# Row offsets for the last sample pair: base table on GpSimd, index arithmetic on VectorE, and the semaphore counts around them

A Trainium2 kernel in raw Bass, reviewed for correctness before it was run.

## The reference

~~~python
import numpy as np
import jax
import jax.numpy as jnp
def _softmax(x, axis=-1):
    return jax.nn.softmax(x, axis=axis)
def _gelu(x):
    return jax.nn.gelu(x, approximate=True)
def _silu(x):
    return jax.nn.silu(x)
def _sigmoid(x):
    return jax.nn.sigmoid(x)
def _layernorm(x, axis=-1, eps=1e-05):
    m = jnp.mean(x, axis=axis, keepdims=True)
    v = jnp.var(x, axis=axis, keepdims=True)
    return (x - m) / jnp.sqrt(v + eps)
def _scatter_add(tgt, idx, src, axis=0):
    return tgt.at[idx].add(src)
def _segment_sum(src, seg, n):
    return jax.ops.segment_sum(src, seg, n)
kernel_name = 'mk_rec_standalone_d1_rec_r8_3bae86'
def setup_inputs(seed: int=0):
    np.random.seed(seed)
    _w = jnp.asarray
    def _rec_inputs():
        import jax
        import jax.numpy as jnp
        _rk = jax.random.key(seed)
        r_dense_features = -0.00338568 + 1.0005 * jax.random.normal(jax.random.fold_in(_rk, 1), (2048, 13), jnp.float32)
        r_sparse_features = jnp.stack([jax.random.randint(jax.random.fold_in(jax.random.fold_in(_rk, 2), 0), (2048,), 2, 12500, jnp.int32), jax.random.randint(jax.random.fold_in(jax.random.fold_in(_rk, 2), 1), (2048,), 1, 99999, jnp.int32), jax.random.randint(jax.random.fold_in(jax.random.fold_in(_rk, 2), 2), (2048,), 0, 12500, jnp.int32), jax.random.randint(jax.random.fold_in(jax.random.fold_in(_rk, 2), 3), (2048,), 5, 12500, jnp.int32), jax.random.randint(jax.random.fold_in(jax.random.fold_in(_rk, 2), 4), (2048,), 20, 99993, jnp.int32), jax.random.randint(jax.random.fold_in(jax.random.fold_in(_rk, 2), 5), (2048,), 0, 99993, jnp.int32), jax.random.randint(jax.random.fold_in(jax.random.fold_in(_rk, 2), 6), (2048,), 2, 99999, jnp.int32), jax.random.randint(jax.random.fold_in(jax.random.fold_in(_rk, 2), 7), (2048,), 2, 99995, jnp.int32), jax.random.randint(jax.random.fold_in(jax.random.fold_in(_rk, 2), 8), (2048,), 0, 99999, jnp.int32), jax.random.randint(jax.random.fold_in(jax.random.fold_in(_rk, 2), 9), (2048,), 2, 99986, jnp.int32), jax.random.randint(jax.random.fold_in(jax.random.fold_in(_rk, 2), 10), (2048,), 4, 99999, jnp.int32), jax.random.randint(jax.random.fold_in(jax.random.fold_in(_rk, 2), 11), (2048,), 15, 99999, jnp.int32), jax.random.randint(jax.random.fold_in(jax.random.fold_in(_rk, 2), 12), (2048,), 0, 99989, jnp.int32), jax.random.randint(jax.random.fold_in(jax.random.fold_in(_rk, 2), 13), (2048,), 5, 99990, jnp.int32), jax.random.randint(jax.random.fold_in(jax.random.fold_in(_rk, 2), 14), (2048,), 2, 99996, jnp.int32), jax.random.randint(jax.random.fold_in(jax.random.fold_in(_rk, 2), 15), (2048,), 3, 99994, jnp.int32), jax.random.randint(jax.random.fold_in(jax.random.fold_in(_rk, 2), 16), (2048,), 0, 99998, jnp.int32), jax.random.randint(jax.random.fold_in(jax.random.fold_in(_rk, 2), 17), (2048,), 13, 99998, jnp.int32), jax.random.randint(jax.random.fold_in(jax.random.fold_in(_rk, 2), 18), (2048,), 10, 12498, jnp.int32), jax.random.randint(jax.random.fold_in(jax.random.fold_in(_rk, 2), 19), (2048,), 0, 99999, jnp.int32), jax.random.randint(jax.random.fold_in(jax.random.fold_in(_rk, 2), 20), (2048,), 0, 99995, jnp.int32), jax.random.randint(jax.random.fold_in(jax.random.fold_in(_rk, 2), 21), (2048,), 1, 99998, jnp.int32), jax.random.randint(jax.random.fold_in(jax.random.fold_in(_rk, 2), 22), (2048,), 1, 99997, jnp.int32), jax.random.randint(jax.random.fold_in(jax.random.fold_in(_rk, 2), 23), (2048,), 2, 99989, jnp.int32), jax.random.randint(jax.random.fold_in(jax.random.fold_in(_rk, 2), 24), (2048,), 6, 12500, jnp.int32), jax.random.randint(jax.random.fold_in(jax.random.fold_in(_rk, 2), 25), (2048,), 2, 99995, jnp.int32)], axis=1)
        return (r_dense_features, r_sparse_features)
    r_dense_features, r_sparse_features = _rec_inputs()
    def _L0_rec_setup():
        import jax, jax.numpy as jnp
        import numpy as np
        B = 2048
        NUM_DENSE = 13
        NUM_SPARSE = 26
        VOCAB = 12500
        EMB = 64
        MLP_DIMS = [512, 256, 64]
        TOP_OUT = 256
        TRIU_I, TRIU_J = np.triu_indices(NUM_SPARSE, k=1)
        key = jax.random.key(seed)
        ks = jax.random.split(key, 12)
        inp = {}
        inp['dense_features'] = jax.random.normal(ks[0], (B, NUM_DENSE), dtype=jnp.float32)
        inp['sparse_features'] = jax.random.randint(ks[1], (B, NUM_SPARSE), 0, VOCAB, dtype=jnp.int64)
        inp['tables'] = jax.random.normal(ks[2], (NUM_SPARSE, VOCAB, EMB), dtype=jnp.float32) * 0.01
        dims = [NUM_DENSE] + MLP_DIMS
        for li in range(3):
            fan_in = dims[li]
            inp[f'W{li}'] = jax.random.normal(ks[3 + li], (dims[li], dims[li + 1]), dtype=jnp.float32) / np.sqrt(fan_in)
            inp[f'b{li}'] = jnp.zeros((dims[li + 1],), dtype=jnp.float32)
        top_in = MLP_DIMS[-1] + NUM_SPARSE * (NUM_SPARSE - 1) // 2
        inp['Wt'] = jax.random.normal(ks[6], (top_in, TOP_OUT), dtype=jnp.float32) / np.sqrt(top_in)
        inp['bt'] = jnp.zeros((TOP_OUT,), dtype=jnp.float32)
        return inp
    _L0_rec_all = _L0_rec_setup()
    _L0_rec_in = {k: v for k, v in _L0_rec_all.items() if k in ('tables', 'W0', 'b0', 'W1', 'b1', 'W2', 'b2', 'Wt', 'bt')}
    del _L0_rec_all
    return {'r_dense_features': r_dense_features, 'r_sparse_features': r_sparse_features, 'L0_rec_tables': _L0_rec_in['tables'], 'L0_rec_W0': _L0_rec_in['W0'], 'L0_rec_b0': _L0_rec_in['b0'], 'L0_rec_W1': _L0_rec_in['W1'], 'L0_rec_b1': _L0_rec_in['b1'], 'L0_rec_W2': _L0_rec_in['W2'], 'L0_rec_b2': _L0_rec_in['b2'], 'L0_rec_Wt': _L0_rec_in['Wt'], 'L0_rec_bt': _L0_rec_in['bt']}
def reference(r_dense_features, r_sparse_features, L0_rec_tables, L0_rec_W0, L0_rec_b0, L0_rec_W1, L0_rec_b1, L0_rec_W2, L0_rec_b2, L0_rec_Wt, L0_rec_bt):
    import jax
    import jax.numpy as jnp
    def _L0_rec_ref(dense_features, sparse_features, tables, W0, b0, W1, b1, W2, b2, Wt, bt):
        import jax, jax.numpy as jnp
        import numpy as np
        B = 2048
        NUM_DENSE = 13
        NUM_SPARSE = 26
        VOCAB = 12500
        EMB = 64
        MLP_DIMS = [512, 256, 64]
        TOP_OUT = 256
        TRIU_I, TRIU_J = np.triu_indices(NUM_SPARSE, k=1)
        x = jax.nn.relu(dense_features @ W0 + b0)
        x = jax.nn.relu(x @ W1 + b1)
        dense_out = jax.nn.relu(x @ W2 + b2)
        emb = jax.vmap(lambda t, idx: t[idx], in_axes=(0, 1), out_axes=1)(tables, sparse_features)
        gram = jnp.einsum('bid,bjd->bij', emb, emb)
        interact = gram[:, TRIU_I, TRIU_J]
        features = jnp.concatenate([dense_out, interact], axis=1)
        return features @ Wt + bt
    y = _L0_rec_ref(r_dense_features, r_sparse_features, L0_rec_tables, L0_rec_W0, L0_rec_b0, L0_rec_W1, L0_rec_b1, L0_rec_W2, L0_rec_b2, L0_rec_Wt, L0_rec_bt)
    return y
_drawn_inputs = setup_inputs
def setup_inputs(seed=0):
    import zlib
    import numpy as np
    out = dict(_drawn_inputs(seed))
    spreads = {'L0_rec_b0': (0.0, 0.1),
     'L0_rec_b1': (0.0, 0.1),
     'L0_rec_b2': (0.0, 0.1),
     'L0_rec_bt': (0.0, 0.1)}
    factors = {'L0_rec_tables': 8.0}
    for name, (base, spread) in spreads.items():
        noise = np.random.default_rng([zlib.crc32(name.encode()), seed]).standard_normal(out[name].shape)
        drawn = base * np.exp(spread * noise) if base else spread * noise
        out[name] = jnp.asarray(drawn.astype(out[name].dtype))
    for name, factor in factors.items():
        out[name] = (out[name] * factor).astype(out[name].dtype)
    return out
~~~

## The kernel before

This version failed with a data race:

~~~text
RaceCondition: Serialization hazard (Pool instruction with Q7 core 0 writing SBUF partitions 32-47 then Pool instruction with Q7 core 2 writing SBUF partitions 32-47): the earlier instruction is Pool instruction #7 and engine Pool is only synchronized with Pool instructions through #4 when the current instruction issues; two Q7 cores both reading, or both writing, the same 16 SBUF partitions at the same time can corrupt data and hang the Pool engine (seen on trn2 hardware). Make the Pool engine wait for the earlier instruction's completion before it issues the current one.
Earlier instruction:
I-3590 :  PL Iota out=[dt.int32@last_base_set+384:[[12, 32], [1, 12]]] pattern=[[25000, 12]] base=12500 channel_multiplier=0  update:S[base_ready]++1
Current instruction:
I-3593 :  PL Iota out=[dt.int32@field_base_set:[[13, 64], [1, 13]]] pattern=[[25000, 13]] base=0 channel_multiplier=0  update:S[base_ready]++1
~~~

~~~python
import concourse.bass as bass
from concourse import mybir
from contextlib import ExitStack
def bass_dlrm_forward(
    nc: bass.Bass,
    dense: bass.AP,
    sparse: bass.AP,
    tables: bass.AP,
    w0: bass.AP,
    b0: bass.AP,
    w1: bass.AP,
    b1: bass.AP,
    w2: bass.AP,
    b2: bass.AP,
    wt: bass.AP,
    bt: bass.AP,
    out: bass.AP,
):
    fp32 = mybir.dt.float32
    i32 = mybir.dt.int32
    u32 = mybir.dt.uint32
    ALU = mybir.AluOpType
    ACT = mybir.ActivationFunctionType
    P = 128
    B, ND = dense.shape
    F = sparse.shape[1]
    VOCAB, EMB = tables.shape[1], tables.shape[2]
    H0, H1, H2 = w0.shape[1], w1.shape[1], w2.shape[1]
    NO = wt.shape[1]
    US = 64
    NU = B // US
    NP = NU // 2
    PR = 3
    ROUNDS = NP // 2
    RS = 4 * US
    NK = F // 2
    FP = 32
    SQ = P // FP
    NG = US // SQ
    HG = NG // 2
    NS = F // SQ + 1
    CHUNKS = [range(0, 4), range(4, 8), range(8, 12), range(12, NK)]
    LAST = len(CHUNKS) - 1
    BY_HAND = [2, 4, 5, 7, 9, 10, 12, 14, 15]
    HAND_K = NK - 1
    LOADED = 32
    ROW = EMB * 4
    LAST_PAIR = NP - 1
    LK = 2 * HAND_K // SQ
    HS = US // 2
    LAST_CHUNKS = [(0, 0, 4), (0, 4, LK), None, (1, 0, 4), (1, 4, 5), (1, 5, LK)]
    HALF_DONE = [3, 6]
    SPARE = [4, 3, 5]
    def gathered(m, c):
        return 2 * len([k for k in CHUNKS[c] if k != HAND_K or m not in BY_HAND])
    def all_gathered(m, c):
        return 16 * sum(gathered(i, c) for i in range(m % PR, m + 1, PR))
    def col(t, g):
        return SQ * t + g - 2
    def first_slot(g):
        return 0 if col(0, g) > 0 else 1
    sparse_v = sparse.rearrange("(h s t) f -> s h t f", h=2, t=NP)
    out_v = out.rearrange("(m t) o -> m t o", t=NP)
    dense_v = dense.rearrange("(m t) d -> m t d", t=NP)
    tables_v = tables.rearrange("f v e -> (f v) e")
    tables_bytes = tables.rearrange("f v e -> (f v e)").bitcast(mybir.dt.uint8)
    ctx = ExitStack()
    with ctx:
        def sb(name, shape, dt=fp32):
            return ctx.enter_context(nc.sbuf_tensor(name, shape, dt))
        def pb(name, shape, dt=fp32):
            return ctx.enter_context(nc.psum_tensor(name, shape, dt))
        def sem(name):
            return ctx.enter_context(nc.semaphore(name))
        ident = sb("ident", [P, P])
        raw_idx = sb("raw_idx", [P, 2, NP, F], i32)
        wrap = sb("wrap", [P, NU, NK])
        capped = sb("capped", [P, NU, NK])
        wrapped = sb("wrapped", [P, NU, NK])
        field_base = sb("field_base", [P, 1, NK], i32)
        by_hand = sb("by_hand", [P, len(BY_HAND), 2, EMB])
        hand_raw = sb("hand_raw", [NU, US, 2], i32)
        hand_wrap = sb("hand_wrap", [NU, US, 2])
        hand_capped = sb("hand_capped", [NU, US, 2])
        hand_wrapped = sb("hand_wrapped", [NU, US, 2])
        hand_row = sb("hand_row", [NU, US, 2])
        hand_off = sb("hand_off", [NU, 2 * US], u32)
        row_idx = sb("row_idx", [P, NU, NK], u32)
        last_raw = sb("last_raw", [P, 4, F], i32)
        last_wrap = sb("last_wrap", [P, 4, LK])
        last_capped = sb("last_capped", [P, 4, LK])
        last_wrapped = sb("last_wrapped", [P, 4, LK])
        last_base = sb("last_base", [P, 1, 2 * LK], i32)
        last_idx = sb("last_idx", [P, 4, LK], u32)
        emb = sb("emb", [P, PR, NK, 2, EMB])
        embT = sb("embT", [P, 2, US, FP])
        gram = sb("gram", [P, 2, NS, P])
        x_sb = sb("x_sb", [P, NP, ND])
        xT = sb("xT", [ND, NP, P])
        w0_sb = sb("w0_sb", [ND, H0])
        w1_sb = sb("w1_sb", [P, H0 // P, H1])
        w2_sb = sb("w2_sb", [P, H1 // P, H2])
        b0_sb = sb("b0_sb", [P, H0 // P])
        b1_sb = sb("b1_sb", [P, H1 // P])
        b2_sb = sb("b2_sb", [H2, 1])
        wd_sb = sb("wd_sb", [H2 + 1, NO])
        w_tri = sb("w_tri", [FP, F - 1, NO])
        w_gram = sb("w_gram", [P, NS, NO])
        h0 = sb("h0", [P, H0 // P, RS])
        h1 = sb("h1", [P, H1 // P, RS])
        h2 = sb("h2", [H2 + 1, ROUNDS, RS])
        out_sb = sb("out_sb", [P, 2, NO])
        rowsT_ps = [pb(f"rowsT_ps_{i}", [P, 4, 2, US]) for i in range(2)]
        gram_ps = pb("gram_ps", [P, 2, HG, P])
        mlp_ps = [pb(f"mlp_ps{i}", [P, 512]) for i in range(2)]
        zeros_set = sem("zeros_set")
        ident_ready = sem("ident_ready")
        base_ready = sem("base_ready")
        idx_in = [sem("idx_in_first"), sem("idx_in_rest")]
        idx_step = sem("idx_step")
        idx_ready = sem("idx_ready")
        later_ready = sem("later_ready")
        last_idx_in = sem("last_idx_in")
        last_idx_ready = sem("last_idx_ready")
        last_rows_in = [sem(f"last_rows_in_{i}") for i in range(len(LAST_CHUNKS))]
        last_rowsT_in_psum = sem("last_rowsT_in_psum")
        last_embT_ready = sem("last_embT_ready")
        hand_idx_in = sem("hand_idx_in")
        hand_idx_step = sem("hand_idx_step")
        hand_idx_ready = sem("hand_idx_ready")
        by_hand_in = [[sem(f"by_hand_in_{i}_{u}") for u in range(2)] for i in range(len(BY_HAND))]
        tri_zeroed = sem("tri_zeroed")
        consts_set = sem("consts_set")
        x_in = sem("x_in")
        xT_in_psum = sem("xT_in_psum")
        xT_ready = sem("xT_ready")
        mlp_w_in = sem("mlp_w_in")
        tri_in = sem("tri_in")
        w_top_in = sem("w_top_in")
        rows_in = [[sem(f"rows_in_{j}_{c}") for c in range(len(CHUNKS))] for j in range(PR)]
        rowsT_in_psum = [sem(f"rowsT_in_psum_{c}") for c in range(len(CHUNKS))]
        embT_ready = [sem(f"embT_ready_{c}") for c in range(len(CHUNKS))]
        gram_in_psum = sem("gram_in_psum")
        gram_ready = sem("gram_ready")
        gram_tail_dve = sem("gram_tail_dve")
        gram_tail_act = sem("gram_tail_act")
        l0_in_psum = sem("l0_in_psum")
        l1_in_psum = sem("l1_in_psum")
        l2_in_psum = sem("l2_in_psum")
        h0_ready = sem("h0_ready")
        h1_ready = sem("h1_ready")
        h2_ready = sem("h2_ready")
        top_in_psum = [sem(f"top_in_psum_{q}") for q in range(2)]
        out_ready = [sem(f"out_ready_{q}") for q in range(2)]
        stored = [sem(f"stored_{q}") for q in range(2)]
        FIRST = 4
        PARTS = [(0, FIRST), (FIRST, NU)]
        def tri_row(i):
            return H2 + i * (F - 1) - i * (i - 1) // 2
        def rowsT_evac(copy, c, m):
            ks = CHUNKS[c]
            return copy(embT[:, m % 2, :, 0:F].rearrange("p s (k x) -> p k x s", x=2)[:, ks.start:ks.stop],
                        rowsT_ps[c % 2][:, 0:len(ks)])
        BLOCKS = [(s, g) for s in range(SQ) for g in range(SQ)]
        DVE_BLOCKS, ACT_BLOCKS = BLOCKS[:8], BLOCKS[8:]
        def last_rowsT_evac(copy, i):
            if LAST_CHUNKS[i] is None:
                return copy(embT[:, LAST_PAIR % 2, :, 2 * HAND_K:F].rearrange("p s x -> p x s"),
                            rowsT_ps[i % 2][:, 0, :, :])
            half, k0, k1 = LAST_CHUNKS[i]
            return copy(embT[:, LAST_PAIR % 2, half * HS:(half + 1) * HS, SQ * k0:SQ * k1].rearrange(
                            "p s (k x) -> p k x s", x=SQ),
                        rowsT_ps[i % 2][:, 0:k1 - k0].rearrange("p k y (x s) -> p k (y x) s", s=HS))
        def gram_evac(copy, blocks, m, half):
            by_quad = gram[:, m % 2, :, :].rearrange("p t (u a s) -> p t u a s", u=2, s=SQ)
            for s, g in blocks:
                t0 = first_slot(g)
                src = s * (F - 1) + col(t0, g) - 1
                last = copy(
                    by_quad[FP * g:FP * (g + 1), t0:NS, :, half * HG:(half + 1) * HG, s],
                    gram_ps[FP * s:FP * (s + 1), :, :, src:src + SQ * (NS - t0 - 1) + 1:SQ].rearrange(
                        "p u a t -> p t u a"))
            return last
        def fetch_rows(eng, u, m, first, stop):
            i, at = BY_HAND.index(m), u * NP + m
            for c0 in range(first, stop, LOADED):
                _, offs = nc.values_load_multi_w_load_instructions(
                    hand_off[at:at + 1, c0:c0 + LOADED], engines=[eng.engine], min_val=0,
                    max_val=(F * VOCAB - 1) * ROW,
                    skip_runtime_bounds_check_because="DVE has clamped the rows to their tables")
                for c, off in enumerate(offs, c0):
                    row = c % 2 * US + c // 2
                    eng.dma_start(by_hand[row:row + 1, i, u, :].bitcast(mybir.dt.uint8),
                                  tables_bytes[bass.ds(off, ROW)].rearrange("(a e) -> a e", a=1)
                                  ).then_inc(by_hand_in[i][u], 16)
        def wait_if_any(eng, semaphore, count):
            if not isinstance(count, int) or count > 0:
                eng.wait_ge(semaphore, count)
        block = ctx.enter_context(nc.Block())
        @block.sync
        def _(sp):
            sp.dma_start(raw_idx[0:US, :, 0:2, :], sparse_v[:, :, 0:2, :]).then_inc(idx_in[0], 16)
            for x in range(2):
                sp.dma_start(raw_idx[x * US:(x + 1) * US, :, 2:NP, :], sparse_v[:, :, 2:NP, :]).then_inc(
                    idx_in[1], 16)
            for h in range(2):
                sp.dma_start(hand_raw[h * NP:(h + 1) * NP, :, :], sparse_v[:, h, :, 2 * HAND_K:2 * HAND_K + 2].rearrange(
                    "s t x -> t s x")).then_inc(hand_idx_in, 16)
            sp.dma_start(w1_sb[:, :, :], w1.rearrange("(c p) n -> p c n", p=P)).then_inc(mlp_w_in, 16)
            sp.dma_start(w2_sb[:, :, :], w2.rearrange("(c p) n -> p c n", p=P)).then_inc(mlp_w_in, 16)
            sp.dma_start(wd_sb[0:H2, :], wt[0:H2, :]).then_inc(w_top_in, 16)
            sp.dma_start(wd_sb[H2:H2 + 1, :], bt.rearrange("(a n) -> a n", a=1)).then_inc(w_top_in, 16)
            sp.wait_ge(hand_idx_ready, 1)
            fetch_rows(sp, 0, BY_HAND[0], 0, P)
            sp.wait_ge(tri_zeroed, 1)
            for i in range(F - 1):
                n = F - 1 - i
                sp.dma_start(w_tri[i:i + 1, i:F - 1, :],
                             wt[tri_row(i):tri_row(i) + n, :].rearrange("(a j) n -> a j n", a=1)).then_inc(tri_in, 16)
            sp.wait_ge(tri_in, 16 * (F - 1))
            for g in range(SQ):
                t0 = first_slot(g)
                sp.dma_start(w_gram[FP * g:FP * (g + 1), t0:NS, :],
                             w_tri[:, col(t0, g) - 1:F - 1:SQ, :]).then_inc(w_top_in, 16)
            for m in BY_HAND[1:]:
                fetch_rows(sp, 0, m, 0, P)
            for q in range(2):
                sp.wait_ge(stored[q], 16 * ROUNDS)
        @block.gpsimd
        def _(pool):
            for x in range(SQ):
                nc.gpsimd.iota(last_base[x * HS:(x + 1) * HS, 0, :], pattern=[[2 * VOCAB, 2 * LK]],
                               base=x * VOCAB, channel_multiplier=0).then_inc(base_ready, 1)
            for x in range(2):
                nc.gpsimd.iota(field_base[x * US:(x + 1) * US, 0, :], pattern=[[2 * VOCAB, NK]],
                               base=x * VOCAB, channel_multiplier=0).then_inc(base_ready, 1)
            pool.wait_ge(base_ready, 6)
            pool.wait_ge(zeros_set, 1)
            nc.gpsimd.affine_select(out=ident[:, :], in_=ident[:, :], pattern=[[-1, P]], base=0,
                                    channel_multiplier=1, compare_op=ALU.not_equal, fill=1.0).then_inc(ident_ready, 1)
            def gather(m):
                wait_if_any(pool, rowsT_in_psum[LAST], m + 1 - PR)
                if m == FIRST // 2:
                    pool.wait_ge(later_ready, 1)
                nc.gpsimd.nop(nofuse=True)
                for c, ks in enumerate(CHUNKS):
                    for k in ks:
                        if k == HAND_K and m in BY_HAND:
                            continue
                        for u in range(2):
                            nc.gpsimd.indirect_dma_start(
                                emb[:, m % PR, k, u, :], None, tables_v[:, :],
                                bass.IndirectOffsetOnAxis(ap=row_idx[:, 2 * m + u, k:k + 1], axis=0),
                            ).then_inc(rows_in[m % PR][c], 16)
            pool.wait_ge(idx_ready, 1)
            for m in range(LAST_PAIR):
                gather(m)
            pool.wait_ge(rowsT_in_psum[LAST], LAST_PAIR + 1 - PR)
            pool.wait_ge(last_idx_ready, 1)
            nc.gpsimd.nop(nofuse=True)
            for i, chunk in enumerate(LAST_CHUNKS):
                if chunk is None:
                    continue
                half, k0, k1 = chunk
                for k in range(k0, k1):
                    for u in range(2):
                        nc.gpsimd.indirect_dma_start(
                            emb[:, LAST_PAIR % PR, half * LK + k, u, :], None, tables_v[:, :],
                            bass.IndirectOffsetOnAxis(ap=last_idx[:, half * 2 + u, k:k + 1], axis=0),
                        ).then_inc(last_rows_in[i], 16)
        @block.vector
        def _(dve):
            nc.vector.memset(ident[:, :], 0.0).then_inc(zeros_set, 1)
            nc.vector.memset(w_gram[:, 0, :], 0.0)
            steps = [0]
            for part, (u0, u1) in enumerate(PARTS):
                dve.wait_ge(idx_in[part], 32)
                halves = [(slice(x * US, (x + 1) * US),
                           raw_idx[x * US:(x + 1) * US, :, u0 // 2:u1 // 2, x:F:2].rearrange("s h t k -> s t h k"))
                          for x in range(2)]
                def by_unit(buf, rows):
                    return buf[rows, u0:u1, :].rearrange("s (t h) k -> s t h k", h=2)
                for rows, raw in halves:
                    nc.vector.tensor_scalar(by_unit(wrap, rows), raw, 0.0, float(VOCAB), ALU.is_lt, ALU.mult)
                    last = nc.vector.tensor_scalar(by_unit(capped, rows), raw, float(VOCAB - 1), None, ALU.min)
                last.then_inc(idx_step, 1)
                dve.wait_ge(idx_step, 2 * part + 1)
                nc.vector.tensor_tensor(wrapped[:, u0:u1, :], capped[:, u0:u1, :], wrap[:, u0:u1, :],
                                        ALU.add).then_inc(idx_step, 1)
                dve.wait_ge(idx_step, 2 * part + 2)
                if part == 0:
                    dve.wait_ge(base_ready, 6)
                dst = row_idx[:, u0:u1, :]
                nc.vector.scalar_tensor_tensor(
                    out=dst, in0=wrapped[:, u0:u1, :], scalar=0.0,
                    in1=field_base[:, :, :].to_broadcast([P, u1 - u0, NK]), op0=ALU.max,
                    op1=ALU.add).then_inc(idx_ready if part == 0 else later_ready, 1)
            dve.wait_ge(hand_idx_in, 32)
            nc.vector.tensor_scalar(hand_wrap[:, :, :], hand_raw[:, :, :], 0.0, float(VOCAB), ALU.is_lt, ALU.mult)
            nc.vector.tensor_scalar(hand_capped[:, :, :], hand_raw[:, :, :], float(VOCAB - 1), None,
                                    ALU.min).then_inc(hand_idx_step, 1)
            dve.wait_ge(hand_idx_step, 1)
            nc.vector.tensor_tensor(hand_wrapped[:, :, :], hand_capped[:, :, :], hand_wrap[:, :, :],
                                    ALU.add).then_inc(hand_idx_step, 1)
            dve.wait_ge(hand_idx_step, 2)
            for x in range(2):
                last = nc.vector.tensor_scalar(hand_row[:, :, x], hand_wrapped[:, :, x], 0.0,
                                               float((2 * HAND_K + x) * VOCAB), ALU.max, ALU.add)
            last.then_inc(hand_idx_step, 1)
            dve.wait_ge(hand_idx_step, 3)
            nc.vector.tensor_scalar(hand_off[:, :], hand_row[:, :, :].rearrange("n s x -> n (s x)"), float(ROW),
                                    None, ALU.mult).then_inc(hand_idx_ready, 1)
            nc.vector.memset(embT[:, :, :, F:FP], 0.0)
            nc.vector.memset(gram[:, :, 0, :], 0.0)
            nc.vector.memset(h2[H2:H2 + 1, :, :], 1.0).then_inc(consts_set, 1)
            nc.vector.memset(w_tri[:, :, :], 0.0).then_inc(tri_zeroed, 1)
            dve.wait_ge(consts_set, 1)
            def embT_evac(m):
                wait_if_any(dve, gram_in_psum, (m - 1) * 2)
                for c in range(len(CHUNKS)):
                    dve.wait_ge(rowsT_in_psum[c], m + 1)
                    rowsT_evac(nc.vector.tensor_copy, c, m).then_inc(embT_ready[c], 1)
            def gram_blocks(m, half):
                wait_if_any(dve, top_in_psum[m % 2], m // 2)
                dve.wait_ge(gram_in_psum, 2 * m + half + 1)
                if m < LAST_PAIR:
                    gram_evac(nc.vector.tensor_copy, BLOCKS, m, half).then_inc(gram_ready, 1)
                else:
                    gram_evac(nc.vector.tensor_copy, DVE_BLOCKS, m, half).then_inc(gram_tail_dve, 1)
            def relu(out, in_, bias):
                return nc.vector.tensor_scalar(out, in_, bias, 0.0, ALU.add, ALU.max)
            def l0_evac(r):
                for half in range(2):
                    dve.wait_ge(l0_in_psum, r * 2 + half + 1)
                    for m in range(2):
                        c = 2 * half + m
                        last = relu(h0[:, c, :], mlp_ps[half][:, m * RS:(m + 1) * RS], b0_sb[:, c:c + 1])
                last.then_inc(h0_ready, 1)
            def l1_evac(r):
                dve.wait_ge(l1_in_psum, r + 1)
                for m in range(2):
                    last = relu(h1[:, m, :], mlp_ps[0][:, m * RS:(m + 1) * RS], b1_sb[:, m:m + 1])
                last.then_inc(h1_ready, 1)
            def l2_evac(r):
                dve.wait_ge(l2_in_psum, r + 1)
                relu(h2[0:H2, r, :], mlp_ps[1][0:H2, 0:RS], b2_sb[:, 0:1]).then_inc(h2_ready, 1)
            def out_evac(m):
                q = m % 2
                dve.wait_ge(top_in_psum[q], m // 2 + 1)
                wait_if_any(dve, stored[q], m // 2 * 16)
                nc.vector.tensor_copy(out_sb[:, q, :], mlp_ps[q][:, 0:NO]).then_inc(out_ready[q], 1)
            def mlp_evac(r):
                l0_evac(r)
                l1_evac(r)
                l2_evac(r)
            def last_index():
                dve.wait_ge(last_idx_in, 128)
                for x in range(SQ):
                    rows, raw = slice(x * HS, (x + 1) * HS), last_raw[x * HS:(x + 1) * HS, :, x:SQ * LK:SQ]
                    nc.vector.tensor_scalar(last_wrap[rows], raw, 0.0, float(VOCAB), ALU.is_lt, ALU.mult)
                    last = nc.vector.tensor_scalar(last_capped[rows], raw, float(VOCAB - 1), None, ALU.min)
                last.then_inc(hand_idx_step, 1)
                dve.wait_ge(hand_idx_step, 4)
                nc.vector.tensor_tensor(last_wrapped[:, :, :], last_capped[:, :, :], last_wrap[:, :, :],
                                        ALU.add).then_inc(hand_idx_step, 1)
                dve.wait_ge(hand_idx_step, 5)
                nc.vector.scalar_tensor_tensor(
                    out=last_idx[:, :, :], in0=last_wrapped[:, :, :], scalar=0.0,
                    in1=last_base[:, :, 0::2].to_broadcast([P, 4, LK]), op0=ALU.max, op1=ALU.add).then_inc(last_idx_ready, 1)
            dve.wait_ge(mlp_w_in, 96)
            mlp_evac(0)
            for m in range(LAST_PAIR):
                embT_evac(m)
                gram_blocks(m, 0)
                if m > 0:
                    out_evac(m - 1)
                gram_blocks(m, 1)
                if m + 1 < ROUNDS:
                    mlp_evac(m + 1)
                if m == 1:
                    last_index()
            dve.wait_ge(gram_in_psum, (LAST_PAIR - 1) * 2)
            for i in range(HALF_DONE[0]):
                dve.wait_ge(last_rowsT_in_psum, i + 1)
                last_rowsT_evac(nc.vector.tensor_copy, i).then_inc(last_embT_ready, 1)
            out_evac(LAST_PAIR - 1)
            gram_blocks(LAST_PAIR, 0)
            for i in range(HALF_DONE[0], HALF_DONE[1]):
                dve.wait_ge(last_rowsT_in_psum, i + 1)
                last_rowsT_evac(nc.vector.tensor_copy, i).then_inc(last_embT_ready, 1)
            gram_blocks(LAST_PAIR, 1)
            out_evac(LAST_PAIR)
        @block.scalar
        def _(act):
            act.dma_start(raw_idx[US:P, :, 0:2, :], sparse_v[:, :, 0:2, :]).then_inc(idx_in[0], 16)
            act.dma_start(x_sb[:, :, :], dense_v).then_inc(x_in, 16)
            act.dma_start(w0_sb[:, :], w0).then_inc(mlp_w_in, 16)
            with nc.allow_non_contiguous_dma(reason="bias columns"):
                act.dma_start(b0_sb[:, :], b0.rearrange("(c p) -> p c", p=P)).then_inc(mlp_w_in, 16)
                act.dma_start(b1_sb[:, :], b1.rearrange("(c p) -> p c", p=P)).then_inc(mlp_w_in, 16)
                act.dma_start(b2_sb[:, :], b2.rearrange("(p c) -> p c", c=1)).then_inc(mlp_w_in, 16)
            for x in range(SQ):
                for a in range(2):
                    act.dma_start(last_raw[x * HS:(x + 1) * HS, 2 * a:2 * a + 2, :],
                                  sparse_v[a * HS:(a + 1) * HS, :, LAST_PAIR, :]).then_inc(last_idx_in, 16)
            for i in range(4):
                act.wait_ge(xT_in_psum, i + 1)
                nc.scalar.copy(xT[:, 4 * i:4 * i + 4, :], rowsT_ps[i % 2][0:ND, :, :, :]).then_inc(xT_ready, 1)
            def store(m):
                act.wait_ge(out_ready[m % 2], m // 2 + 1)
                act.dma_start(out_v[:, m:m + 1, :], out_sb[:, m % 2:m % 2 + 1, :]).then_inc(stored[m % 2], 16)
            pieces = [(m, c0) for m in BY_HAND for c0 in range(0, P, LOADED)]
            act.wait_ge(hand_idx_ready, 1)
            for i, (m, c0) in enumerate(pieces):
                for done in range(LAST_PAIR):
                    if done * 7 // 3 + 7 == i:
                        store(done)
                fetch_rows(act, 1, m, c0, c0 + LOADED)
            for done in range(LAST_PAIR):
                if done * 7 // 3 + 7 >= len(pieces):
                    store(done)
            act.wait_ge(top_in_psum[LAST_PAIR % 2], LAST_PAIR // 2)
            for half in range(2):
                act.wait_ge(gram_in_psum, LAST_PAIR * 2 + half + 1)
                gram_evac(nc.scalar.copy, ACT_BLOCKS, LAST_PAIR, half).then_inc(gram_tail_act, 1)
            store(LAST_PAIR)
        @block.tensor
        def _(pe):
            pe.wait_ge(ident_ready, 1)
            pe.wait_ge(x_in, 16)
            for t in range(NP):
                i, u = t // 4, t % 4
                if u == 0 and i >= 2:
                    pe.wait_ge(xT_ready, i - 1)
                last = nc.tensor.transpose(rowsT_ps[i % 2][0:ND, u, :, :], x_sb[:, t, :], ident[:, :])
                if u == 3:
                    last.then_inc(xT_in_psum, 1)
            pe.wait_ge(xT_ready, 4)
            pe.wait_ge(mlp_w_in, 96)
            pe.wait_ge(consts_set, 1)
            def mlp_l0(r):
                wait_if_any(pe, h2_ready, r)
                for half in range(2):
                    wait_if_any(pe, out_ready[half], (r - half) // 2)
                    nc.tensor.nop(nofuse=True)
                    for m in range(2):
                        c = 2 * half + m
                        last = nc.tensor.matmul(mlp_ps[half][:, m * RS:(m + 1) * RS], w0_sb[:, c * P:(c + 1) * P],
                                                xT[:, bass.ds(r * 2, 2), :], start=True, stop=True)
                    last.then_inc(l0_in_psum, 1)
            def mlp_l1(r):
                pe.wait_ge(h0_ready, r + 1)
                for m in range(2):
                    for c in range(H0 // P):
                        last = nc.tensor.matmul(mlp_ps[0][:, m * RS:(m + 1) * RS], w1_sb[:, c, m * P:(m + 1) * P],
                                                h0[:, c, :], start=(c == 0), stop=(c == H0 // P - 1))
                last.then_inc(l1_in_psum, 1)
            def mlp_l2(r):
                pe.wait_ge(h1_ready, r + 1)
                for c in range(H1 // P):
                    last = nc.tensor.matmul(mlp_ps[1][0:H2, 0:RS], w2_sb[:, c, :], h1[:, c, :],
                                            start=(c == 0), stop=(c == H1 // P - 1))
                last.then_inc(l2_in_psum, 1)
            def last_transposes(i):
                if LAST_CHUNKS[i] is None:
                    for u in range(2):
                        pe.wait_ge(by_hand_in[BY_HAND.index(LAST_PAIR)][u], 16 * P)
                    rows = [by_hand[:, BY_HAND.index(LAST_PAIR), :, :]]
                else:
                    half, k0, k1 = LAST_CHUNKS[i]
                    pe.wait_ge(last_rows_in[i], 16 * 2 * (k1 - k0))
                    rows = [emb[:, LAST_PAIR % PR, half * LK + k, :, :] for k in range(k0, k1)]
                if i < 2:
                    pe.wait_ge(embT_ready[i + 2], LAST_PAIR)
                else:
                    pe.wait_ge(last_embT_ready, i - 1)
                nc.tensor.nop(nofuse=True)
                for n, row in enumerate(rows):
                    last = nc.tensor.transpose(rowsT_ps[i % 2][:, n, :, :], row.rearrange("p u e -> p (u e)"),
                                               ident[:, :])
                last.then_inc(last_rowsT_in_psum, 1)
            def spare(n):
                for _ in range(n):
                    nc.tensor.matmul(mlp_ps[0][:, NO:2 * NO], ident[:, :], w_gram[:, 0, :], start=True, stop=True)
            def transposes(m):
                for c, ks in enumerate(CHUNKS):
                    pe.wait_ge(rows_in[m % PR][c], all_gathered(m, c))
                    own = HAND_K in ks and m in BY_HAND
                    if own:
                        for u in range(2):
                            pe.wait_ge(by_hand_in[BY_HAND.index(m)][u], 16 * P)
                    wait_if_any(pe, embT_ready[(c + 2) % 4], m if c < 2 else m + 1)
                    nc.tensor.nop(nofuse=True)
                    for k in ks:
                        rows = by_hand[:, BY_HAND.index(m), :, :] if own and k == HAND_K else emb[:, m % PR, k, :, :]
                        last = nc.tensor.transpose(rowsT_ps[c % 2][:, k - ks.start, :, :],
                                                   rows.rearrange("p u e -> p (u e)"), ident[:, :])
                    last.then_inc(rowsT_in_psum[c], 1)
            def gram_products(m, half):
                if m == LAST_PAIR and half == 1:
                    pe.wait_ge(gram_tail_dve, 1)
                    pe.wait_ge(gram_tail_act, 1)
                else:
                    wait_if_any(pe, gram_ready, 2 * m + half)
                if m == LAST_PAIR:
                    pe.wait_ge(last_embT_ready, HALF_DONE[half])
                else:
                    pe.wait_ge(embT_ready[LAST], m + 1)
                nc.tensor.nop(nofuse=True)
                for a in range(HG):
                    for u in range(2):
                        at = (half * HG + a) * SQ
                        samples = embT[u * EMB:(u + 1) * EMB, m % 2, at:at + SQ, :]
                        last = nc.tensor.matmul(gram_ps[:, u, a, 0:SQ * (F - 1)], samples.rearrange("p s f -> p (s f)"),
                                                samples[:, :, 1:F], start=True, stop=True)
                last.then_inc(gram_in_psum, 1)
            def top(m):
                q = m % 2
                pe.wait_ge(h2_ready, min(m + 2, ROUNDS))
                nc.tensor.matmul(mlp_ps[q][:, 0:NO], h2[:, m // 2, q * P:(q + 1) * P], wd_sb[:, :], start=True, stop=False)
                if m == LAST_PAIR:
                    pe.wait_ge(gram_tail_dve, 2)
                    pe.wait_ge(gram_tail_act, 2)
                else:
                    pe.wait_ge(gram_ready, 2 * m + 2)
                for t in range(NS):
                    last = nc.tensor.matmul(mlp_ps[q][:, 0:NO], gram[:, q, t, :], w_gram[:, t, :],
                                            start=False, stop=(t == NS - 1))
                last.then_inc(top_in_psum[q], 1)
            def mlp(r):
                mlp_l0(r)
                mlp_l1(r)
                mlp_l2(r)
            mlp(0)
            for m in range(LAST_PAIR):
                transposes(m)
                gram_products(m, 0)
                if m == 1:
                    pe.wait_ge(w_top_in, 96)
                    pe.wait_ge(tri_zeroed, 1)
                if m > 0:
                    top(m - 1)
                gram_products(m, 1)
                if m + 1 < ROUNDS:
                    mlp(m + 1)
            last_transposes(0)
            last_transposes(1)
            top(LAST_PAIR - 1)
            last_transposes(2)
            gram_products(LAST_PAIR, 0)
            last_transposes(3)
            spare(SPARE[0])
            last_transposes(4)
            spare(SPARE[1])
            last_transposes(5)
            gram_products(LAST_PAIR, 1)
            spare(SPARE[2])
            top(LAST_PAIR)
_INS = ['r_dense_features', 'r_sparse_features', 'L0_rec_tables', 'L0_rec_W0', 'L0_rec_b0', 'L0_rec_W1',
        'L0_rec_b1', 'L0_rec_W2', 'L0_rec_b2', 'L0_rec_Wt', 'L0_rec_bt']
_OUTS = [((2048, 256), 'float32')]
def kernel(**inputs):
    import numpy as _np
    import concourse.bacc as _bacc
    from concourse import mybir as _mybir
    from concourse.bass_utils import run_bass_kernel_spmd as _run
    nc = _bacc.Bacc("TRN2", target_bir_lowering=False, num_devices=1)
    arrays, args = {}, []
    for name in _INS:
        a = _np.ascontiguousarray(inputs[name])
        arrays[f"in_{name}_dram"] = a
        args.append(nc.dram_tensor(f"in_{name}_dram", a.shape, _mybir.dt.from_np(a.dtype), kind="ExternalInput").ap())
    for i, (shape, dtype) in enumerate(_OUTS):
        dt = _mybir.dt.from_np(_np.dtype(dtype))
        args.append(nc.dram_tensor(f"out_{i}_dram", shape, dt, kind="ExternalOutput").ap())
    bass_dlrm_forward(nc, *args)
    r = _run(nc, [arrays], core_ids=[0])
    got = tuple(r.results[0][f"out_{i}_dram"] for i in range(len(_OUTS)))
    return got[0]
~~~

## The change

The last pair gathers its embedding rows four features at a time, so each 32-partition group needs its own table base. The change drops the separate `last_base` table and its four iotas, and reuses `field_base`, which already holds `2*VOCAB*k` plus one table for the upper 64 partitions. VectorE adds every second entry of it into a new `last_row` buffer, then adds a constant per 32-partition group to complete the row number. GpSimd keeps only the two `field_base` iotas, and the waits on `base_ready` fall from 6 to 2.

~~~diff
--- before.py
+++ after.py
@@ -89,9 +89,9 @@
         last_raw = sb("last_raw", [P, 4, F], i32)
         last_wrap = sb("last_wrap", [P, 4, LK])
         last_capped = sb("last_capped", [P, 4, LK])
         last_wrapped = sb("last_wrapped", [P, 4, LK])
-        last_base = sb("last_base", [P, 1, 2 * LK], i32)
+        last_row = sb("last_row", [P, 4, LK])
         last_idx = sb("last_idx", [P, 4, LK], u32)
         emb = sb("emb", [P, PR, NK, 2, EMB])
         embT = sb("embT", [P, 2, US, FP])
         gram = sb("gram", [P, 2, NS, P])
@@ -227,15 +227,12 @@
             for q in range(2):
                 sp.wait_ge(stored[q], 16 * ROUNDS)
         @block.gpsimd
         def _(pool):
-            for x in range(SQ):
-                nc.gpsimd.iota(last_base[x * HS:(x + 1) * HS, 0, :], pattern=[[2 * VOCAB, 2 * LK]],
-                               base=x * VOCAB, channel_multiplier=0).then_inc(base_ready, 1)
             for x in range(2):
                 nc.gpsimd.iota(field_base[x * US:(x + 1) * US, 0, :], pattern=[[2 * VOCAB, NK]],
                                base=x * VOCAB, channel_multiplier=0).then_inc(base_ready, 1)
-            pool.wait_ge(base_ready, 6)
+            pool.wait_ge(base_ready, 2)
             pool.wait_ge(zeros_set, 1)
             nc.gpsimd.affine_select(out=ident[:, :], in_=ident[:, :], pattern=[[-1, P]], base=0,
                                     channel_multiplier=1, compare_op=ALU.not_equal, fill=1.0).then_inc(ident_ready, 1)
             def gather(m):
@@ -288,9 +285,9 @@
                 nc.vector.tensor_tensor(wrapped[:, u0:u1, :], capped[:, u0:u1, :], wrap[:, u0:u1, :],
                                         ALU.add).then_inc(idx_step, 1)
                 dve.wait_ge(idx_step, 2 * part + 2)
                 if part == 0:
-                    dve.wait_ge(base_ready, 6)
+                    dve.wait_ge(base_ready, 2)
                 dst = row_idx[:, u0:u1, :]
                 nc.vector.scalar_tensor_tensor(
                     out=dst, in0=wrapped[:, u0:u1, :], scalar=0.0,
                     in1=field_base[:, :, :].to_broadcast([P, u1 - u0, NK]), op0=ALU.max,
@@ -364,10 +361,17 @@
                 nc.vector.tensor_tensor(last_wrapped[:, :, :], last_capped[:, :, :], last_wrap[:, :, :],
                                         ALU.add).then_inc(hand_idx_step, 1)
                 dve.wait_ge(hand_idx_step, 5)
                 nc.vector.scalar_tensor_tensor(
-                    out=last_idx[:, :, :], in0=last_wrapped[:, :, :], scalar=0.0,
-                    in1=last_base[:, :, 0::2].to_broadcast([P, 4, LK]), op0=ALU.max, op1=ALU.add).then_inc(last_idx_ready, 1)
+                    out=last_row[:, :, :], in0=last_wrapped[:, :, :], scalar=0.0,
+                    in1=field_base[:, :, 0:2 * LK:2].to_broadcast([P, 4, LK]), op0=ALU.max,
+                    op1=ALU.add).then_inc(hand_idx_step, 1)
+                dve.wait_ge(hand_idx_step, 6)
+                for x in range(SQ):
+                    rows = slice(x * HS, (x + 1) * HS)
+                    last = nc.vector.tensor_scalar(last_idx[rows], last_row[rows], float((x - x // 2) * VOCAB), None,
+                                                   ALU.add)
+                last.then_inc(last_idx_ready, 1)
             dve.wait_ge(mlp_w_in, 96)
             mlp_evac(0)
             for m in range(LAST_PAIR):
                 embT_evac(m)
~~~

## The check

The check is the build for the chip, then a run in the instruction-level simulator with its race detector on. The run must end, and the outputs must be finite and agree with the reference within bounds. The ways it can end:

A. it passes
B. a data race: two accesses to the same memory (SBUF, PSUM or DRAM) that nothing orders, a PSUM bank conflict among them
C. a semaphore race: a wait that different increments can meet, or an increment or clear that is not ordered with a wait and can change what the wait sees
D. deadlock or hang: instructions wait on each other for ever, whether the build finds the cycle, the simulator stops, or the run times out
E. NaN or inf turns up in an output or on the way
F. wrong values: finite, but they differ from the reference by more than the check allows
G. a read of memory that was never written or still holds another tile's data, or an access out of bounds
H. the build refuses the kernel: no space, an operand or instruction that the hardware rules do not allow, or a check of the builder such as low-precision accumulation
I. the chip stops the program with an error

## The review, before the run

**Pool hazard.** The report showed that an iota starting at partition 32 has core 0 writing partitions 32-47, so cores count from the instruction's start partition. The two remaining iotas start at 0 and 64. Cores 0-3 write 0-63, then 64-127, so no 16-partition group is written by two cores. The full-width `affine_select` would pair core 4 with partitions 64-79, but `pool.wait_ge(base_ready, 2)` stands before it. Safe.

**`base_ready`.** There are two increments, both from Pool. Both waits are now 2, and no 6 is left. No reference to `last_base` remains.

**Base arithmetic.** `field_base[p, k]` is `25000*k + (p//64)*12500`. The slice `0:2*LK:2` is `0:12:2`, six entries inside NK=13, giving `50000*k + (x//2)*12500` for group x = p//32. The added constant `(x - x//2)*VOCAB` is 0, 1, 1, 2 tables. The totals are 0, 1, 2, 3 tables, which is feature `4k + x`, matching `last_raw[..., x:SQ*LK:SQ]`. The largest row is below 325000, exact in fp32, and fp32 to u32 output already appears in `hand_off`.

**VectorE steps.** `hand_idx_step` reaches 3 in the by-hand part, then 4 (capped), 5 (wrapped), 6 (`last_row`). The wait for 6 stands before `last_row` is read. Only the last of four `tensor_scalar` calls raises `last_idx_ready`; VectorE is in order, and the file uses that pattern elsewhere. The two-input instruction starts both inputs at partition 0. `field_base` is never rewritten.

**Last gather.** `last_idx_in` gets 8 x 16 = 128. Emb slot 0 is free after `rowsT_in_psum[LAST]` >= 13. Slots `half*LK + k` run 0 to 11. Each chunk waits for `16*2*(k1-k0)`, exactly what is issued.

**Last transposes and evacuation.** Bank reuse is guarded by `embT_ready[i + 2]` >= 15, then `last_embT_ready` >= i-1. embT slot 1 is free at `gram_in_psum` >= 28. Half-1 evacuations write samples 32-63 while the half-0 products read 0-31. The rearrangement sends column `x*32+s` to feature `4k+x`, as needed.

**Gram tail.** VectorE reads PSUM partitions 0-63 (s = 0, 1) and ScalarE 64-127, so the quadrants differ. `gram_products(15, 1)` waits for both tail semaphores at 1; `top(15)` waits for both at 2.

**Deadlock.** ScalarE issues `store(12)` before piece 35 of the by-hand rows. It needs `out_evac(12)`, which runs in loop trip 13, before the pair-15 rows are needed. `out_evac(14)` needs `top(14)`, issued before `last_transposes(2)`. No cycle found.

**Space and initial values.** SBUF use is roughly 130 KB per partition, and `last_row` adds 96 bytes. PSUM uses all 8 banks. The embT padding and gram slot 0 are zeroed under `consts_set`.

**Least trusted place.** `spare` writes `mlp_ps[0][:, NO:2 * NO]` while `out_evac(14)` reads columns 0:NO of that same bank. Before `spare(SPARE[0])` and `spare(SPARE[1])`, PE has waited for `last_embT_ready` only up to 3, and `out_evac(14)` comes after that third increment on VectorE. The first wait covering it is `last_embT_ready` >= 4 in `last_transposes(5)`. So 7 matmuls have no semaphore edge against the read.

The bytes are disjoint, and 16 gram products plus four transposes separate the two in practice. The Trainium skill's PSUM page says the same bank and quadrant collide even at disjoint columns and asks for guarding by bank. A detector that orders by bank rather than by byte or by time would object here. The code is unchanged, and the tuned-looking counts `[4, 3, 5]` suggest it has run before, which is evidence rather than proof.

The changed lines themselves are closed.

A 0.60, B 0.29, C 0.02, D 0.02, E 0.01, F 0.03, G 0.01, H 0.02, I 0.00

Forecast: A.

## The result

The version failed with a data race.

~~~text
PsumBankConflict: PSUM bank conflict (core 0): PE WRITE(mlp_ps0) and the earlier DVE READ(mlp_ps0) both use PSUM bank 6, partitions 0-31, and nothing orders them: the earlier instruction is DVE instruction #652 and engine PE is only synchronized with DVE instructions through #651. Two engines may not access one 2048-byte PSUM bank within the same 32-partition quadrant at the same time, reads included and whether or not their bytes overlap (here partitions 0-127 on DVE and 0-127 on PE): the bank is one single-ported RAM per partition and the hardware does not arbitrate. On trn2 the NEFF runs to completion and NRT reports TRAINIUM_NC_ERROR_TYPE_PSUM_COLLISION (NRT_EXEC_COMPLETED_WITH_ERR, code 1004), a colliding read can return corrupted data and a colliding Activation or DVE write is mostly dropped; measured for every pairing of a PE write, an Activation read or write and a DVE read or write in one block, clean across quadrants and across banks. Order the two with a semaphore wait, or put them on different banks. (neuron-cc's scheduler fences such pairs, in a pass concourse does not run; Tile serializes the accesses to each PSUM bank.)
Prior Instruction I-5685 : DVE TensorCopy wait:S[stored_0]>=112 out=[dt.float32@out_sb_set:[[512, 128], [1, 256]]] in=[dt.float32@mlp_ps0_set:[[512, 128], [1, 256]]]  update:S[out_ready_0]++1
Current Instruction I-10623 :  PE Matmult out=[dt.float32@mlp_ps0_set+256:[[512, 128], [1, 256]]] in=[dt.float32@w_gram_set:[[1792, 128], [1, 256]], dt.float32@ident_set:[[128, 128], [1, 128]]] start_tensor_calc=True stop_tensor_calc=True tile_size=(128, 128) tile_position=(0, 0) 
~~~

## The repair

A later version passed the same check. Against the failing version:

~~~diff
--- before.py
+++ after.py
@@ -484,8 +484,9 @@
                                                ident[:, :])
                 last.then_inc(last_rowsT_in_psum, 1)
             def spare(n):
+                pe.wait_ge(out_ready[(LAST_PAIR - 1) % 2], (LAST_PAIR - 1) // 2 + 1)
                 for _ in range(n):
-                    nc.tensor.matmul(mlp_ps[0][:, NO:2 * NO], ident[:, :], w_gram[:, 0, :], start=True, stop=True)
+                    nc.tensor.matmul(mlp_ps[(LAST_PAIR - 1) % 2][:, 0:NO], ident[:, :], w_gram[:, 0, :], start=True, stop=True)
             def transposes(m):
                 for c, ks in enumerate(CHUNKS):
                     pe.wait_ge(rows_in[m % PR][c], all_gathered(m, c))
~~~

## Why

The fault lies in the tail of the PE program and in the last evacuations on VectorE. The changed index code plays no part in it.

**The two accesses.** `mlp_ps` tiles are `[P, 512]` fp32, so each is 2048 bytes per partition, one whole bank. `spare` writes `mlp_ps[0][:, NO:2 * NO]`, columns 256 to 511. `out_evac(m)` reads `mlp_ps[q][:, 0:NO]`, columns 0 to 255, with `q = m % 2`. For q = 0 the bytes are disjoint but the bank is the same, on partitions 0-127 in both cases.

**Which read.** The message shows `wait:S[stored_0]>=112`. The code waits for `m // 2 * 16` on `stored[q]`, so 112 means m // 2 = 7. With q = 0 that is m = 14, hence `out_evac(LAST_PAIR - 1)`.

**Order on VectorE.** After the loop it runs:
1. the evacuations i = 0, 1, 2, which raise `last_embT_ready` to 3;
2. `out_evac(14)`;
3. `gram_blocks(15, 0)`;
4. the evacuations i = 3, 4, 5.

**What PE has waited for.**
- `gram_products(LAST_PAIR, 0)` waits for `last_embT_ready` at `HALF_DONE[0]` = 3.
- `last_transposes(3)` waits for 2, and `last_transposes(4)` for 3.
- `last_transposes(5)` waits for 4, the first wait that implies `out_evac(14)` is over.

`spare(SPARE[0])` and `spare(SPARE[1])` both stand before that last wait. There PE knows of nothing later on VectorE than the third evacuation, and the read comes after it. This agrees with "only synchronized with DVE instructions through #651" against #652.

`spare(SPARE[2])` was already ordered. It follows `gram_products(LAST_PAIR, 1)`, which waits for `gram_tail_dve` at 1, raised after `out_evac(14)`.

The message does not say which `spare` call holds I-10623. `spare(SPARE[0])` is the first in code order, and the second call has the same gap.

**The version before.** The diff leaves `spare`, `out_evac` and the tail untouched, so the same gap was present. That run reported a Pool iota pair instead. This run reports a different hazard, so the change got past that report.

**The repair.** The line that cures the fault is `pe.wait_ge(out_ready[(LAST_PAIR - 1) % 2], (LAST_PAIR - 1) // 2 + 1)`, which is `out_ready[0]` >= 8. That semaphore rises once for each even m from 0 to 14, eight times, and the eighth is attached to the copy of `out_evac(14)` itself. Every spare matmul therefore starts after the read completes. This is a real ordering.

It closes no cycle. On PE, `top(14)` and `last_transposes(2)` come before the first `spare`. `out_evac(14)` needs those two, and the earlier stores that ScalarE issues. The later version passed the check.

In the same diff, `mlp_ps[(LAST_PAIR - 1) % 2]` is still `mlp_ps[0]`, so the index picks the same bank. Moving from `NO:2 * NO` to `0:NO` adds no order. It puts the writes on the very bytes that were read, which is safe in the first two calls only because of the wait. The wait alone, with the old columns, should also pass; not run.

The evidence does not show how close in time the two accesses came in the simulator.

## On a chip

Yes, if the two overlap in time: the Trainium skill's PSUM page reports that a TensorE write and a VectorE read in one bank and quadrant raise `PSUM_COLLISION` even at disjoint columns, and that the colliding read mostly gets wrong data, which here would be output rows of pair 14. By the code, the overlap depends on how late `out_evac(14)` runs, for it also waits on a store, `stored[0]` >= 112. No chip run is shown.

## The review in hindsight

The review found the exact fault: the bank, the read in `out_evac(14)`, the seven matmuls of the first two `spare` calls, and `last_embT_ready` >= 4 as the first covering wait. It then gave A 0.60 and B 0.29.

The first wrong step is "16 gram products plus four transposes separate the two in practice". No semaphore bounds that distance. `out_evac` also holds `wait_if_any(dve, stored[q], m // 2 * 16)`, so the copy can wait for a DMA store of unknown length. The review left that wait out of its timing argument.

The second is "The code is unchanged, and the tuned-looking counts `[4, 3, 5]` suggest it has run before". The only earlier run shown stopped on a hazard between two early Pool iotas, so it cleared nothing in the tail. Its message also reasoned by synchronization ("only synchronized with Pool instructions through #4"). That spoke for a checker that asks for an order and does not measure a gap. The check named PSUM bank conflicts among its races.

The account of the changed lines agrees with the result, which reports a fault outside them.

## What to carry to other kernels

Filler matmuls are real PSUM writes: for each, find the accesses to the same bank by other engines, before and after it, and the waits that order them against it. Compare whole banks and quadrants, because disjoint columns do not help, and do not accept a count of instructions in between as an order. When a run stopped on an early hazard, unchanged code behind it still has to be checked.
